# A change to a kernel

A Trainium2 kernel in Tile. Each change is traced through the code before it is run; then its result is given, and at the end why.

## The inputs

From the reference program:

~~~python
kernel_name = 'mk_flamingo_gated_d1_seqx_r2_7afba2'
~~~

The reference program's inputs, by name, type and shape:

~~~text
x: float32 [8, 512, 1024]
ctx_2048: float32 [8, 512, 1024]
mask_Bx1x2048_fk1: float32 [8, 1, 1024]
g_xattn: float32 [1]
g_ffn: float32 [1]
L0_xattn_Wq: float32 [512, 512]
L0_xattn_bq: float32 [512]
L0_xattn_Wk: float32 [512, 512]
L0_xattn_bk: float32 [512]
L0_xattn_Wv: float32 [512, 512]
L0_xattn_bv: float32 [512]
L0_ffn_input2: float32 [1024, 1024]
L0_ffn_scale: float32 []
L0_ffn_scale1: float32 []
~~~

## The kernel

This version passes the check below. Parts that the changes do not touch are left out, as marked.

~~~python
from contextlib import ExitStack
import concourse.bass as bass
import concourse.tile as tile
from concourse import mybir
from concourse.masks import make_identity
from concourse._compat import with_exitstack
F32 = mybir.dt.float32
FR = mybir.dt.float32r
BF = mybir.dt.bfloat16
I32 = mybir.dt.int32
AF = mybir.ActivationFunctionType
ALU = mybir.AluOpType
AX = mybir.AxisListType
PSUM = bass.MemoryType.PSUM
DRAM = bass.MemoryType.DRAM
NB, C, T, H, D = 8, 512, 1024, 16, 32
NG = 4
HG = 4
EPS = 1e-5
BIG = 1000.0
KS = 101
# ... lines 22 to 36 stand in the diff
    tc: tile.TileContext,
    x: bass.AP,
    src: bass.AP,
    mask: bass.AP,
    g_xattn: bass.AP,
    g_ffn: bass.AP,
    wqT: bass.AP,
    bq: bass.AP,
    wkT: bass.AP,
    bk: bass.AP,
    wvT: bass.AP,
    bv: bass.AP,
    in2: bass.AP,
# ... lines 50 to 52 left out
):
    nc = tc.nc
    isq = 1.0 / (D ** 0.5)
    ET = mybir.EngineType
    ctx.enter_context(tc.manual_schedule(engines={ET.PE, ET.Activation, ET.DVE, ET.Pool}))
    const = ctx.enter_context(tc.tile_pool(name="const", bufs=1))
    dram = ctx.enter_context(tc.tile_pool(name="dram", bufs=1, space=DRAM))
    qhd = [dram.tile([C, T], F32, name=f"qh{b}") for b in range(NB)]
    qld = [dram.tile([C, T], F32, name=f"ql{b}") for b in range(NB)]
    khd = [dram.tile([C, T], F32, name=f"kh{b}") for b in range(NB)]
    kld = [dram.tile([C, T], F32, name=f"kl{b}") for b in range(NB)]
    vd = [dram.tile([T, C], F32, name=f"v{b}") for b in range(NB)]
    mqd = dram.tile([NB, 5, T], F32, name="mqd")
    mkd = dram.tile([NB, 7, T], F32, name="mkd")
    msd = [dram.tile([H, 2, T], F32, name=f"ms{b}") for b in range(NB)]
    rsd = [dram.tile([H, T], F32, name=f"rs{b}") for b in range(NB)]
    rid = [dram.tile([H, T], F32, name=f"ri{b}") for b in range(NB)]
    ident = const.tile([128, 128], F32, name="ident")
    make_identity(nc, ident)
    identb = const.tile([128, 128], BF, name="identb")
    nc.vector.tensor_copy(identb, ident)
    ones = const.tile([128, D], F32, name="ones")
# ... lines 75 to 93 left out
    q2 = const.tile([128, T // 128, T], BF, name="q2")
    smc = const.tile([128, NB, T // 128], F32, name="smc")
    nc.sync.dma_start(out=smc, in_=mask.rearrange("b o (j p) -> p (b o) j", p=128))
    tm64 = const.tile([64, NB * 2, 32], F32, name="tm64")
    for i in range(HG):
# ... lines 99 to 103 left out
    def load_k(kt, b, h0, n):
        hs = khd[b][h0 * D:(h0 + n) * D, :].rearrange("(h d) t -> d h t", d=D)
        ls = kld[b][h0 * D:(h0 + n) * D, :].rearrange("(h d) t -> d h t", d=D)
        nc.sync.dma_start(out=kt[0:32, 0:n, :], in_=hs)
        nc.sync.dma_start(out=kt[32:64, 0:n, :], in_=hs)
        nc.sync.dma_start(out=kt[64:96, 0:n, :], in_=ls)
        nc.sync.dma_start(
            out=kt[96:103, 0:n, :], in_=mkd[b].unsqueeze(1).broadcast_to([7, n, T])
        )
    def load_q(qt, b, h0, n, t0, tn):
        hs = qhd[b][h0 * D:(h0 + n) * D, t0:t0 + tn].rearrange("(h d) t -> d h t", d=D)
        ls = qld[b][h0 * D:(h0 + n) * D, t0:t0 + tn].rearrange("(h d) t -> d h t", d=D)
        nc.sync.dma_start(out=qt[0:32, 0:n, :], in_=ls)
        nc.sync.dma_start(out=qt[32:64, 0:n, :], in_=hs)
        nc.sync.dma_start(out=qt[64:96, 0:n, :], in_=hs)
        nc.sync.dma_start(
            out=qt[96:101, 0:n, :],
            in_=mqd[b][:, t0:t0 + tn].unsqueeze(1).broadcast_to([5, n, tn]),
        )
    def quant0(y, t):
        nc.vector.tensor_scalar(
            t.bitcast(I32), y.bitcast(I32), 0x7F800000, None, ALU.bitwise_and
        )
        nc.vector.tensor_scalar(t, t, QSUB, RND, ALU.max, ALU.mult)
        nc.gpsimd.tensor_tensor(y, y, t, ALU.add)
    def quant1(y, t, q):
# ... lines 130 to 142 stand in the diff
        xc = {}
        tmb = {}
        xst = {}
        wt = {}
        bcol = {}
        def tm_load(b):
            t = tmp_.tile([128, T], F32, name="tmb")
            nc.sync.dma_start(out=t, in_=mask[b, 0].partition_broadcast(128))
            tmb[b] = t
        def prep_w(nm, w, s):
            hi = wp.tile([128, 4, C], FR, name=f"w{nm}h")
            lo = wp.tile([128, 4, C], FR, name=f"w{nm}l")
            for c in range(4):
                raw = stg.tile([128, C], F32, name="full")
                nc.sync.dma_start(out=raw, in_=w[bass.ts(c, 128), :])
                if s is not None:
                    nc.vector.tensor_scalar(raw, raw, s, None, ALU.mult)
                nc.scalar.copy(hi[:, c, :], raw)
                nc.vector.tensor_tensor(
                    lo[:, c, :], raw, hi[:, c, :].bitcast(F32), ALU.subtract
                )
            wt[nm] = (hi, lo)
        def prep_bias(nm, bb, s):
            t = wp.tile([128, 4], F32, name=f"b{nm}c")
            nc.sync.dma_start(out=t, in_=bb.rearrange("(o p) -> p o", p=128))
# ... lines 168 to 184 stand in the diff
            ve, r, u, nb = (w[:, i:i + 1] for i in range(4))
            g = nc.gpsimd
            g.tensor_scalar(ve, mv[:, 1:2], EPS, None, ALU.add)
            g.tensor_tensor(r, ve, nhalf, ALU.pow)
            g.tensor_tensor(u, r, r, ALU.mult)
            g.tensor_tensor(u, u, ve, ALU.mult)
            g.tensor_scalar(u, u, -0.5, 1.5, ALU.mult, ALU.add)
            g.tensor_tensor(r, r, u, ALU.mult)
            g.tensor_tensor(nb, r, mv[:, 0:1], ALU.mult)
# ... lines 194 to 215 stand in the diff
            cr = craw.tile([128, 512], F32, name="cr")
            nc.sync.dma_start(out=cr, in_=src[b, bass.ts(c, 128), bass.ts(h, 512)])
            cst[b, c, h] = cr
        def pc2(b, c, h):
            cr = cst[b, c, h]
            nc.gpsimd.tensor_tensor(cr, cr, tmb[b][:, bass.ts(h, 512)], ALU.mult)
        def pc3(b, c, h):
            t = xcp.tile([128, 2, 512], FR, name="xc")
            nc.scalar.copy(t[:, 0, :], cst[b, c, h])
            xc["c", b, c, h] = t
        def pc4(b, c, h):
            t = xc["c", b, c, h]
            nc.gpsimd.tensor_tensor(
                t[:, 1, :], cst[b, c, h], t[:, 0, :].bitcast(F32), ALU.subtract
            )
        def mask_rows():
            f = stg.tile([64, 4, 128], F32, name="full")
            m8 = f[:, 3, :]
            nc.sync.dma_start(out=m8, in_=mask.rearrange("b o (a c) -> (b o a) c", c=128))
            mr = ekp.tile([64, 12, 128], FR, name="ekt")
            nc.vector.tensor_scalar(f[:, 0, :], m8, BIG, -BIG, ALU.mult, ALU.add)
            nc.vector.tensor_scalar(f[:, 1, :], m8, -BIG, None, ALU.mult)
            nc.vector.tensor_scalar(f[:, 2, :], m8, -BIG, BIG, ALU.mult, ALU.add)
            for d, i in ((0, 0), (2, 1), (4, 1), (7, 2), (8, 2)):
                nc.vector.tensor_copy(mr[:, d, :], f[:, i, :])
            for d, s, i in ((1, 0, 0), (3, 2, 1), (9, 7, 2)):
                nc.vector.tensor_tensor(
                    mr[:, d, :], f[:, i, :], mr[:, s, :].bitcast(F32), ALU.subtract
# ... lines 244 to 249 left out
            for b in range(NB):
# ... lines 251 to 259 left out
        def q2a(k):
            w = ekp.tile([128, 2, T], F32, name="ekt")
# ... lines 262 to 265 left out
        def q2b(k):
            quant1(q2s[k][:, 0, :], q2s[k][:, 1, :], q2[:, k, :])
        PASSES = ((0, 0), (0, 1), (1, 0))
        def chain_mm(ch, ps, n0, n1):
            kind, b, o, h = ch
            for n in range(n0, n1):
                wi, xi = PASSES[n // 4]
                c = n % 4
                if kind == "v":
                    lhsT = xc["c", b, c, h][:, xi, bass.ts(o, 128)]
                    rhs = wt["v"][wi][:, c, :]
                else:
                    lhsT = wt[kind][wi][:, c, bass.ts(o, 128)]
                    rhs = xc["x" if kind == "q" else "c", b, c, h][:, xi, :]
                nc.tensor.matmul(
                    out=ps, lhsT=lhsT, rhs=rhs, start=(n == 0), stop=(n == 11)
                )
# ... lines 283 to 297 stand in the diff
                )
        def ev2(ch):
            hi = stg.tile([128, 512], FR, name="hi")
            nc.scalar.copy(hi, evs[ch][0])
            evs[ch].append(hi)
        def ev3(ch):
            kind, b, o, h = ch
            full, hi = evs.pop(ch)
            lo = stg.tile([128, 512], FR, name="lo")
            nc.gpsimd.tensor_tensor(lo, full, hi.bitcast(F32), ALU.subtract)
            dh, dl = (qhd, qld) if kind == "q" else (khd, kld)
            nc.sync.dma_start(
                out=dh[b][bass.ts(o, 128), bass.ts(h, 512)], in_=hi.bitcast(F32)
            )
            nc.sync.dma_start(
                out=dl[b][bass.ts(o, 128), bass.ts(h, 512)], in_=lo.bitcast(F32)
# ... lines 314 to 333 stand in the diff
                        nc.tensor.matmul(
                            out=ps[:, bass.ts(h, 512)],
                            lhsT=qt[0:KS, i, bass.ts(tt, 128)].bitcast(FR),
                            rhs=kt[0:KS, i, bass.ts(h, 512)].bitcast(FR),
# ... lines 338 to 386 stand in the diff
        def run(i):
# ... lines 388 to 480 stand in the diff
    p_m = ctx.enter_context(tc.tile_pool(name="p_m", bufs=1, space=PSUM))
    units = [(b, g, hf) for b in range(NB) for g in range(NG) for hf in range(2)]
    NU = len(units)
    NS = 8 * NU
    ktile = {}
    qtile = {}
    vt = {}
    xt = {}
    sched = {}
    def at(s, pos, fn):
        sched.setdefault((s, pos), []).append(fn)
    def run(s, pos):
        for fn in sched.pop((s, pos), ()):
            fn()
    def load_unit(u):
        b, g, hf = units[u]
        if hf == 0:
            kt = kp.tile([KM, HG, T], F32, name="kt")
            load_k(kt, b, g * HG, HG)
# ... lines 500 to 513 stand in the diff
        nc.sync.dma_start(out=t, in_=x[b, bass.ts(g, 128), :])
        xt[b, g] = t
    def load_v(b, j):
        t = vp.tile([128, C], F32, name="vt")
        nc.sync.dma_start(out=t, in_=vd[b][bass.ts(j, 128), :])
# ... lines 519 to 573 stand in the diff
    accs = {}
    rcs = {}
    def av_out(u):
        t = op_.tile([128, 512], F32, name="av_sb")
        nc.scalar.copy(t, avs_[u])
# ... lines 579 to 606 stand in the diff
            in_=rsd[b][g * HG:(g + 1) * HG, hs].rearrange("h (a c) -> h a c", c=32),
        )
        rcs[u] = r
    def sums2(u):
        b, g, hf = units[u]
        r = rcs[u]
        nc.vector.reciprocal(r, r)
        nc.vector.tensor_tensor(r, r, tm64[:, 2 * b + hf, :], ALU.mult)
        nc.sync.dma_start(
            out=rid[b][g * HG:(g + 1) * HG, bass.ts(hf, 512)].rearrange(
                "h (a c) -> h a c", c=32
            ),
            in_=r,
        )
        rec = op_.tile([128, 512], F32, name="rec")
        for i in range(HG):
            nc.sync.dma_start(
                out=rec[bass.ts(i, D), :],
                in_=rid[b][g * HG + i, bass.ts(hf, 512)].partition_broadcast(D),
            )
        rcs[u] = rec
    def resid0(u):
        t = avs_[u]
        nc.vector.tensor_tensor(t, t, rcs[u], ALU.mult)
    def resid1(u):
        b, g, hf = units[u]
        xs = xt[b, g][:, bass.ts(hf, 512)]
        nc.vector.tensor_tensor(xs, xs, avs_[u], ALU.add)
    def stat(u):
        b, g, hf = units[u]
        if hf == 0:
            bst[b, g] = smb.tile([128, 2, 6], F32, name="st2")
        nc.vector.bn_stats(bst[b, g][:, hf, :], xt[b, g][:, bass.ts(hf, 512)])
    def ln2a(b, g):
        mv = smb.tile([128, 2], F32, name="mv2")
        nc.vector.bn_aggr(mv, bst[b, g].rearrange("p a b -> p (a b)"))
        w = smb.tile([128, 3], F32, name="w2")
        ve, r, u = (w[:, i:i + 1] for i in range(3))
        e = nc.gpsimd
        e.tensor_scalar(ve, mv[:, 1:2], EPS, None, ALU.add)
        e.tensor_tensor(r, ve, nhalf, ALU.pow)
        e.tensor_tensor(u, r, r, ALU.mult)
        e.tensor_tensor(u, u, ve, ALU.mult)
        e.tensor_scalar(u, u, -0.5, 1.5, ALU.mult, ALU.add)
        e.tensor_tensor(r, r, u, ALU.mult)
        e.tensor_tensor(r, r, sc, ALU.mult)
        tails[b, g] = [mv, r]
    def ln2b(b, g):
        mv, r = tails[b, g]
        y = tp_.tile([128, T], F32, name="y")
        nc.vector.tensor_scalar(y, xt[b, g], mv[:, 0:1], r, ALU.subtract, ALU.mult)
        tails[b, g] = [y]
    def ln2q(b, g, z):
        if z == 0:
            tails[b, g].append(tp_.tile([128, T], F32, name="yt"))
        y, t = tails[b, g]
        if z == 0:
            nc.vector.tensor_scalar(
                t.bitcast(I32), y.bitcast(I32), 0x7F800000, None, ALU.bitwise_and
            )
        elif z == 1:
            nc.vector.tensor_scalar(t, t, QSUB, RND, ALU.max, ALU.mult)
        else:
            nc.gpsimd.tensor_tensor(y, y, t, ALU.add)
    def ln2c(b, g):
        q1 = tp_.tile([128, T], BF, name="q1")
        quant1(*tails[b, g], q1)
        tails[b, g] = q1
    def trq(b, g, k0):
        q1 = tails[b, g][0] if k0 else tails[b, g]
        if k0 == 0:
            tails[b, g] = (q1, p_m.tile([128, T], BF, name="ps_m"))
        ps = tails[b, g][1]
        for k in range(k0, k0 + 4):
            nc.tensor.transpose(ps[:, bass.ts(k, 128)], q1[:, bass.ts(k, 128)], identb)
    def trc(b, g):
        q1T = tp_.tile([128, 8, 128], BF, name="q1T")
        nc.scalar.copy(q1T.rearrange("p a b -> p (a b)"), tails[b, g][1])
        tails[b, g] = [q1T, None]
    def ffn(b, g, nh, k0):
        if k0 == 0:
            tails[b, g][1] = p_m.tile([128, 512], F32, name="ps_m")
        q1T, ps = tails[b, g]
        for k in range(k0, k0 + 2):
            nc.tensor.matmul(
                out=ps,
                lhsT=q1T[:, k, :],
                rhs=q2[:, k, bass.ts(nh, 512)],
                start=(k == 0),
                stop=(k == 7),
            )
    def fin(b, g, nh):
        o = op_.tile([128, 512], F32, name="o")
        nc.vector.scalar_tensor_tensor(
            o, tails[b, g][1], tf, xt[b, g][:, bass.ts(nh, 512)], ALU.mult, ALU.add
        )
        nc.sync.dma_start(out=out[b, bass.ts(g, 128), bass.ts(nh, 512)], in_=o)
    load_unit(0)
    load_unit(1)
    load_x(0, 0)
    for j in range(8):
        load_v(0, j)
    for u in range(NU):
# ... lines 710 to 768 stand in the diff
            if live:
                ps = p_qk.tile([128, 2, 512], F32, name="ps_qk")
                for i in range(2):
                    h = 2 * p + i
                    nc.tensor.matmul(
                        out=ps[:, i, :],
                        lhsT=ktile[b, g][0:KM, h, bass.ts(j, 128)].bitcast(FR),
                        rhs=qtile[u][0:KM, h, :].bitcast(FR),
                        start=True,
                        stop=True,
                    )
                P = pt.tile([128, 2, 512], F32, name="P")
# ... lines 781 to 800 stand in the diff
            for h in range(HG):
                nc.tensor.matmul(
                    out=avs_[u][bass.ts(h, D), :],
                    lhsT=vt[b, j][:, bass.ds((g * HG + h) * D, D)],
                    rhs=pts[h // 2][:, h % 2, :],
                    start=(j == 0),
                    stop=(j == 7),
                )
# ... lines 809 to 815 stand in the diff
            load_v(b + 1, j - 1)
        if live and g == 0 and hf == 0 and b > 0 and j == 0:
            load_v(b, 7)
_INS = [
    "x", "ctx_2048", "mask_Bx1x2048_fk1", "g_xattn", "g_ffn",
    "L0_xattn_Wq", "L0_xattn_bq", "L0_xattn_Wk", "L0_xattn_bk", "L0_xattn_Wv", "L0_xattn_bv",
    "L0_ffn_input2", "L0_ffn_scale", "L0_ffn_scale1",
]
_OUTS = [((8, 512, 1024), "float32")]
def kernel(**inputs):
    import numpy as _np
    import concourse.bacc as _bacc
# ... lines 828 to 832 left out
    for name in _INS:
        a = _np.asarray(inputs[name])
        if name in ("L0_xattn_Wq", "L0_xattn_Wk", "L0_xattn_Wv"):
            a = a.T
        a = _np.ascontiguousarray(a.reshape(1) if a.ndim == 0 else a)
        arrays[f"in_{name}_dram"] = a
        args.append(nc.dram_tensor(f"in_{name}_dram", a.shape, _mybir.dt.from_np(a.dtype), kind="ExternalInput").ap())
    for i, (shape, dtype) in enumerate(_OUTS):
        dt = _mybir.dt.from_np(_np.dtype(dtype))
        args.append(nc.dram_tensor(f"out_{i}_dram", shape, dt, kind="ExternalOutput").ap())
# ... lines 843 to 847 left out
~~~

## The check

Each version is built for the chip and then run in the instruction-level simulator with its race detector on. The run must end, and the outputs must be finite and agree with the reference within bounds. A version can fail by a data race, a semaphore race, a deadlock, NaN or inf, wrong values, a read of memory that it has not written, or a refusal by the build. The simulator fills memory that was never written with NaN and refuses most reads of bytes that still belong to an earlier tile. Tile gives a tile its slot at its first write; tiles of one tag take their slots in the order in which the code first writes them, while other ready work may be reordered; a deadlock over slots is found when the kernel is built.

## Change 1, to the kernel above

~~~diff
--- before.py
+++ after.py
@@ -22,15 +22,12 @@
 KM = 103
 RND = 1.5 * 2.0 ** 20
 QSUB = 2.0 ** -6
-EARLY = (2, 1, 2, 1)
-def n_early(b, g):
-    return 0 if b == NB - 1 else EARLY[g]
-def on_dve(n0, j, p):
-    if n0 == 2:
-        return j == 7
-    if n0 == 1:
-        return p == 1 and j in (4, 7)
-    return j in (4, 7) or (p == 1 and j == 2)
+EARLY = (4, 2, 0, 0)
+PAT = (2, 3, 3, 2, 3, 3, 2, 2)
+def early_tiles(b, i):
+    return 0 if b == NB - 1 else EARLY[i]
+def late_heads(b):
+    return [i for i in range(HG) if early_tiles(b, i) < 4]
 @with_exitstack
 def tile_gated_xattn_ffn(
     ctx: ExitStack,
@@ -130,13 +127,14 @@
         nc.vector.tensor_tensor(q, y, t, ALU.subtract)
     with ExitStack() as actx:
         wp = actx.enter_context(tc.tile_pool(name="w", bufs=1))
-        xraw = actx.enter_context(tc.tile_pool(name="xraw", bufs=2))
+        xraw = actx.enter_context(tc.tile_pool(name="xraw", bufs=5))
         craw = actx.enter_context(tc.tile_pool(name="craw", bufs=2))
         xcp = actx.enter_context(tc.tile_pool(name="xc", bufs=16))
         stg = actx.enter_context(tc.tile_pool(name="stg", bufs=2))
         tmp_ = actx.enter_context(tc.tile_pool(name="tmb", bufs=2))
         ekp = actx.enter_context(tc.tile_pool(name="ek", bufs=2))
-        junk = actx.enter_context(tc.tile_pool(name="junk", bufs=2))
+        junk = actx.enter_context(tc.tile_pool(name="junk", bufs=1))
+        vst = actx.enter_context(tc.tile_pool(name="vst", bufs=2))
         sm = actx.enter_context(tc.tile_pool(name="sma", bufs=2))
         pp = actx.enter_context(tc.tile_pool(name="pp", bufs=3, space=PSUM))
         pq = actx.enter_context(tc.tile_pool(name="pq", bufs=2, space=PSUM))
@@ -168,17 +166,16 @@
             if s is not None:
                 nc.vector.tensor_scalar(t, t, s, None, ALU.mult)
             bcol[nm] = t
-        def px_load(b, c):
-            xr = xraw.tile([128, T], F32, name="xr")
-            nc.sync.dma_start(out=xr, in_=x[b, bass.ts(c, 128), :])
-            xst[b, c] = [xr]
+        def px_load(b, c, h):
+            xr = xraw.tile([128, 512], F32, name="xr")
+            nc.sync.dma_start(out=xr, in_=x[b, bass.ts(c, 128), bass.ts(h, 512)])
+            xst[b, c, h] = xr
         def px1(b, c, h):
             if h == 0:
-                xst[b, c].append(sm.tile([128, 2, 6], F32, name="bst"))
-            xr, st = xst[b, c][0:2]
-            nc.vector.bn_stats(st[:, h, :], xr[:, bass.ts(h, 512)])
+                xst[b, c] = [sm.tile([128, 2, 6], F32, name="bst")]
+            nc.vector.bn_stats(xst[b, c][0][:, h, :], xst[b, c, h])
         def px2(b, c):
-            st = xst[b, c][1]
+            st = xst[b, c][0]
             mv = sm.tile([128, 2], F32, name="bmv")
             nc.vector.bn_aggr(mv, st.rearrange("p a b -> p (a b)"))
             w = sm.tile([128, 4], F32, name="bw")
@@ -194,22 +191,20 @@
             g.tensor_scalar(nb, nb, -1.0, 0.0, ALU.mult, ALU.add)
             xst[b, c] += [r, nb]
         def px3(b, c, h):
-            xr, _, r, nb = xst[b, c]
-            xs = xr[:, bass.ts(h, 512)]
+            xs = xst[b, c, h]
+            _, r, nb = xst[b, c]
             nc.scalar.activation(xs, xs, AF.Identity, bias=nb, scale=r)
         def px4(b, c, h):
-            xs = xst[b, c][0][:, bass.ts(h, 512)]
+            xs = xst[b, c, h]
             nc.gpsimd.tensor_tensor(xs, xs, tmb[b][:, bass.ts(h, 512)], ALU.mult)
         def px5(b, c, h):
-            xs = xst[b, c][0][:, bass.ts(h, 512)]
             t = xcp.tile([128, 2, 512], FR, name="xc")
-            nc.scalar.copy(t[:, 0, :], xs)
+            nc.scalar.copy(t[:, 0, :], xst[b, c, h])
             xc["x", b, c, h] = t
         def px6(b, c, h):
-            xs = xst[b, c][0][:, bass.ts(h, 512)]
             t = xc["x", b, c, h]
             nc.gpsimd.tensor_tensor(
-                t[:, 1, :], xs, t[:, 0, :].bitcast(F32), ALU.subtract
+                t[:, 1, :], xst[b, c, h], t[:, 0, :].bitcast(F32), ALU.subtract
             )
         cst = {}
         def pc1(b, c, h):
@@ -283,15 +278,16 @@
         evs = {}
         def ev1(ch, ps):
             kind, b, o, h = ch
-            full = stg.tile([128, 512], F32, name="full")
-            evs[ch] = [full]
             if kind == "v":
+                full = vst.tile([128, 512], F32, name="vfull")
                 j = 4 * h + o
                 nc.vector.scalar_tensor_tensor(
                     full, bvb, smc[:, b, j:j + 1], ps, ALU.mult, ALU.add
                 )
                 nc.sync.dma_start(out=vd[b][bass.ts(j, 128), :], in_=full)
             else:
+                full = stg.tile([128, 512], F32, name="full")
+                evs[ch] = [full]
                 nc.vector.scalar_tensor_tensor(
                     full, tmb[b][:, bass.ts(h, 512)], bcol[kind][:, o:o + 1], ps,
                     ALU.mult, ALU.add,
@@ -314,20 +310,25 @@
             )
         exq = []
         def early(b):
-            ld, tiles = {}, []
+            tiles = []
+            heads = [i for i in range(HG) if early_tiles(b, i) > 0]
+            cols = [
+                (i, 4 * hf + t)
+                for i in heads for hf in range(2) for t in range(early_tiles(b, i))
+            ]
+            nr = len(cols)
             for g in range(NG):
-                n = n_early(b, g)
-                if n == 0:
+                if nr == 0:
                     continue
                 box = {}
-                def load(b=b, g=g, n=n, box=box):
+                def load(g=g, box=box):
                     kt = ekp.tile([KM, 2, T], F32, name="ekt")
-                    load_k(kt, b, g * HG, n)
+                    load_k(kt, b, g * HG, len(heads))
                     qt = ekp.tile([KS, 2, T], F32, name="eqt")
-                    load_q(qt, b, g * HG, n, 0, T)
+                    load_q(qt, b, g * HG, len(heads), 0, T)
                     box["k"], box["q"] = kt, qt
-                    box["st"] = sm.tile([128, 2, n, 8], F32, name="est")
-                def tl(i, tt, b=b, g=g, n=n, box=box):
+                    box["st"] = sm.tile([128, 2, nr], F32, name="est")
+                def tl(n, i, tt, box=box):
                     kt, qt, st = box["k"], box["q"], box["st"]
                     ps = pp.tile([128, T], F32, name="pp")
                     for h in range(2):
@@ -338,49 +339,51 @@
                             start=True,
                             stop=True,
                         )
-                    nm = st[:, 0, i, tt:tt + 1]
+                    nm = st[:, 0, n:n + 1]
                     nc.vector.tensor_reduce(nm, ps, AX.X, ALU.max, negate=True)
                     def ex():
                         jk = junk.tile([128, T], BF, name="jk")
                         nc.scalar.activation(
-                            jk, ps, AF.Exp, bias=nm, accum_out=st[:, 1, i, tt:tt + 1]
+                            jk, ps, AF.Exp, bias=nm, accum_out=st[:, 1, n:n + 1]
                         )
                     exq.append(ex)
-                def fin1(n=n, box=box):
-                    st = box["st"]
+                def fin1(box=box):
                     tp = pp.tile([128, T], F32, name="pp")
                     for z in range(2):
                         nc.tensor.transpose(
-                            tp[0:n * 8, bass.ts(z, 128)],
-                            st[:, z].rearrange("p i t -> p (i t)"),
-                            ident,
+                            tp[0:nr, bass.ts(z, 128)], box["st"][:, z, :], ident
                         )
                     box["tp"] = tp
-                def fin2(b=b, g=g, n=n, box=box):
-                    tp, nr, h0 = box["tp"], n * 8, g * HG
-                    me = sm.tile([16, 2, 128], FR, name="emh")
+                def fin2(g=g, box=box):
+                    tp = box["tp"]
+                    me = vst.tile([16, 3, 128], FR, name="vfull")
                     nc.vector.tensor_copy(me[0:nr, 0, :], tp[0:nr, 0:128])
                     nc.vector.tensor_tensor(
                         me[0:nr, 1, :], tp[0:nr, 0:128], me[0:nr, 0, :].bitcast(F32), ALU.subtract
                     )
-                    rr = sm.tile([16, 128], F32, name="err")
-                    nc.vector.tensor_copy(rr[0:nr], tp[0:nr, 128:256])
-                    for i in range(n):
-                        nc.sync.dma_start(
-                            out=msd[b][h0 + i].rearrange("z (a c) -> a z c", c=128),
-                            in_=me[bass.ts(i, 8)].bitcast(F32),
-                        )
-                    nc.sync.dma_start(
-                        out=rsd[b][h0:h0 + n, :].rearrange("h (a c) -> (h a) c", c=128),
-                        in_=rr[0:nr],
-                    )
+                    me = me.bitcast(F32)
+                    nc.vector.tensor_copy(me[0:nr, 2, :], tp[0:nr, 128:256])
+                    r = 0
+                    for i in heads:
+                        h = g * HG + i
+                        n = early_tiles(b, i)
+                        for hf in range(2):
+                            t = slice(512 * hf, 512 * hf + 128 * n)
+                            nc.sync.dma_start(
+                                out=msd[b][h, :, t].rearrange("z (a c) -> a z c", c=128),
+                                in_=me[r:r + n, 0:2, :],
+                            )
+                            nc.sync.dma_start(
+                                out=rsd[b][h, t].rearrange("(a c) -> a c", c=128),
+                                in_=me[r:r + n, 2, :],
+                            )
+                            r += n
                 k0 = len(tiles)
-                ld.setdefault(max(0, k0 - 12), []).append(load)
-                for i in range(n):
-                    for tt in range(8):
-                        tiles.append((lambda i=i, tt=tt, tl=tl: tl(i, tt), None))
-                tiles[-1] = (tiles[-1][0], (fin1, fin2))
-            return ld, tiles
+                for n, (i, tt) in enumerate(cols):
+                    tiles.append([None, lambda n=n, i=i, tt=tt, tl=tl: tl(n, i, tt), None])
+                tiles[k0][0] = load
+                tiles[-1][2] = (fin1, fin2)
+            return tiles
         todo = {}
         def at(i, fn, *a):
             todo.setdefault(i, []).append((fn, a))
@@ -388,93 +391,88 @@
             for fn, a in todo.pop(i, ()):
                 fn(*a)
         tm_load(0)
-        px_load(0, 0)
-        px_load(0, 1)
-        prep_w("q", wqT, isq)
-        prep_bias("q", bq, isq)
         for c in range(4):
-            if c >= 2:
-                px_load(0, c)
-            px1(0, c, 0)
-            px1(0, c, 1)
-            px2(0, c)
-            for f in (px3, px4, px5, px6):
-                f(0, c, 0)
-                f(0, c, 1)
+            pc1(0, c, 0)
         prep_w("k", wkT, None)
         prep_bias("k", bk, None)
+        for c in range(4):
+            pc2(0, c, 0)
+            pc3(0, c, 0)
+            pc4(0, c, 0)
         prep_w("v", wvT, None)
         bvb = wp.tile([128, C], F32, name="bvb")
         nc.sync.dma_start(out=bvb, in_=bv.partition_broadcast(128))
-        for c in range(4):
-            for f in (pc1, pc2, pc3, pc4):
-                f(0, c, 0)
+        prep_w("q", wqT, isq)
+        prep_bias("q", bq, isq)
         NSUB = 72
+        LAG = 9
+        def plan_x(b, z):
+            for c in range(4):
+                y = z + 9 * c
+                for h in range(2):
+                    at(max(0, y - 6 + 3 * h), px_load, b, c, h)
+                    for d, f in ((0, px1), (7, px3), (8, px4), (13, px5), (14, px6)):
+                        at(y + d + 3 * h, f, b, c, h)
+                at(y + 4, px2, b, c)
+        def plan_c(b, h, z, w=6):
+            for c in range(4):
+                for d, f in ((0, pc1), (5, pc2), (7, pc3), (8, pc4)):
+                    at(z + w * c + d, f, b, c, h)
+        plan_c(0, 1, 0, 4)
+        plan_x(0, 3)
         for b in range(NB):
             z = b * NSUB
-            for c in range(4):
-                y = z + 5 * c
-                for d, f in ((0, pc1), (5, pc2), (7, pc3), (9, pc4)):
-                    at(y + d, f, b, c, 1)
             if b + 1 < NB:
-                at(z + 6, tm_load, b + 1)
-                for c in range(4):
-                    y = z + 16 + 8 * c
-                    at(y - 8, px_load, b + 1, c)
-                    for h in range(2):
-                        for d, f in ((0, px1), (6, px3), (8, px4), (11, px5), (13, px6)):
-                            at(y + d + h, f, b + 1, c, h)
-                    at(y + 2, px2, b + 1, c)
-                    y = z + 48 + 5 * c
-                    for d, f in ((-4, pc1), (0, pc2), (2, pc3), (4, pc4)):
-                        at(y + d, f, b + 1, c, 0)
+                at(z + 12, tm_load, b + 1)
+                plan_c(b + 1, 0, z + 21)
+                plan_c(b + 1, 1, z + 45)
+                plan_x(b + 1, z + NSUB - 3)
             if b == 0:
                 at(1, mask_rows)
                 for k in range(8):
-                    at(6 + 6 * k, q2a, k)
-                    at(12 + 6 * k, q2b, k)
+                    at(12 + 6 * k, q2a, k)
+                    at(18 + 6 * k, q2b, k)
+            tiles = early(b)
+            for n, (load, fn, fins) in enumerate(tiles):
+                q = n * NSUB * 2 // (3 * len(tiles)) if False else n
+                sub = z + NSUB + LAG + 3 * (n // 2) + 1 + n % 2
+                if load is not None:
+                    at(max(sub - 18, z + NSUB + 4), load)
+                def go(fn=fn, fins=fins, sub=sub):
+                    fn()
+                    at(sub + 1, exq.pop())
+                    if fins is not None:
+                        at(sub + 5, fins[0])
+                        at(sub + 6, fins[1])
+                at(sub, go)
         for b in range(NB):
-            chains = [("q", b, o, h) for h in range(2) for o in range(4)]
+            chains = []
             for h in range(2):
                 chains += [("k", b, o, h) for o in range(4)]
                 chains += [("v", b, o, h) for o in range(4)]
-            ld, tiles = early(b - 1) if b > 0 else ({}, [])
-            nx = 0
-            for f in ld.pop(0, ()):
-                f()
+            chains += [("q", b, o, h) for h in range(2) for o in range(4)]
             for i, ch in enumerate(chains):
                 ps = pq.tile([128, 512], F32, name="pq")
                 for k in range(3):
                     sub = b * NSUB + 3 * i + k
                     chain_mm(ch, ps, 4 * k, 4 * k + 4)
-                    want = -(-(3 * i + k + 1) * len(tiles) // NSUB)
-                    new = None
-                    if nx < want:
-                        for f in ld.pop(nx, ()):
-                            f()
-                        tiles[nx][0]()
-                        at(sub + 1, exq.pop())
-                        if tiles[nx][1] is not None:
-                            f1, f2 = tiles[nx][1]
-                            at(sub + 5, f1)
-                            at(sub + 6, f2)
-                        nx += 1
                     run(sub)
                 at(sub + 1, ev1, ch, ps)
                 if ch[0] != "v":
                     at(sub + 2, ev2, ch)
                     at(sub + 3, ev3, ch)
-        for i in range(NB * NSUB, NB * NSUB + 12):
+        for i in range(NB * NSUB, NB * NSUB + LAG + 12):
             run(i)
     kp = ctx.enter_context(tc.tile_pool(name="kst", bufs=2))
     qp_ = ctx.enter_context(tc.tile_pool(name="qst", bufs=3))
     vp = ctx.enter_context(tc.tile_pool(name="vp", bufs=9))
     pt = ctx.enter_context(tc.tile_pool(name="pt", bufs=8))
     ap_ = ctx.enter_context(tc.tile_pool(name="acc", bufs=2))
+    ap2 = ctx.enter_context(tc.tile_pool(name="acc2", bufs=1))
     tp_ = ctx.enter_context(tc.tile_pool(name="tail", bufs=1))
     xp = ctx.enter_context(tc.tile_pool(name="xp", bufs=2))
     op_ = ctx.enter_context(tc.tile_pool(name="ob", bufs=2))
-    smb = ctx.enter_context(tc.tile_pool(name="smb", bufs=4))
+    smb = ctx.enter_context(tc.tile_pool(name="smb", bufs=3))
     p_pre = ctx.enter_context(tc.tile_pool(name="p_pre", bufs=2, space=PSUM))
     p_qk = ctx.enter_context(tc.tile_pool(name="p_qk", bufs=2, space=PSUM))
     p_av = ctx.enter_context(tc.tile_pool(name="p_av", bufs=1, space=PSUM))
@@ -500,14 +498,6 @@
             ktile[b, g] = kt
         qt = qp_.tile([KM, HG, 512], F32, name="qt")
         load_q(qt, b, g * HG, HG, hf * 512, 512)
-        n = n_early(b, g)
-        if n:
-            nc.sync.dma_start(
-                out=qt[101:103, 0:n, :],
-                in_=msd[b][g * HG:g * HG + n, :, bass.ts(hf, 512)].rearrange(
-                    "h r t -> r h t"
-                ),
-            )
         qtile[u] = qt
     def load_x(b, g):
         t = xp.tile([128, T], F32, name="xt")
@@ -519,55 +509,58 @@
         vt[b, j] = t
     def pre_atoms(u):
         b, g, hf = units[u]
-        n0 = n_early(b, g)
-        n = HG - n0
+        late = late_heads(b)
+        cols = [(i, t) for i in late for t in range(early_tiles(b, i), 4)]
+        nr = len(cols)
         box = {}
-        def one(i, tt, sh):
+        def one(n, i, tt, sh):
             if "mx" not in box:
-                box["mx"] = smb.tile([128, n, 4, 2], F32, name="mx")
+                box["mx"] = smb.tile([128, nr, 2], F32, name="mx")
             ps = p_pre.tile([128, 512], F32, name="ps_pre")
             nc.tensor.matmul(
                 out=ps,
-                lhsT=qtile[u][0:KS, n0 + i, bass.ts(tt, 128)].bitcast(FR),
-                rhs=ktile[b, g][0:KS, n0 + i, bass.ts(sh, 512)].bitcast(FR),
+                lhsT=qtile[u][0:KS, i, bass.ts(tt, 128)].bitcast(FR),
+                rhs=ktile[b, g][0:KS, i, bass.ts(sh, 512)].bitcast(FR),
                 start=True,
                 stop=True,
             )
-            nc.vector.tensor_reduce(
-                box["mx"][:, i, tt, sh:sh + 1], ps, AX.X, ALU.max
-            )
+            nc.vector.tensor_reduce(box["mx"][:, n, sh:sh + 1], ps, AX.X, ALU.max)
         def fin0():
-            nm = smb.tile([128, n, 4], F32, name="nm")
+            nm = smb.tile([128, nr], F32, name="nm")
             nc.vector.tensor_reduce(nm, box["mx"], AX.X, ALU.max, negate=True)
             box["nm"] = nm
         def fin1():
-            nr = n * 4
             tp = p_pre.tile([128, 512], F32, name="ps_pre")
-            nc.tensor.transpose(
-                tp[0:nr, 0:128], box["nm"].rearrange("p i t -> p (i t)"), ident
-            )
+            nc.tensor.transpose(tp[0:nr, 0:128], box["nm"], ident)
+            box["tp"] = tp
+        def fin2():
+            tp = box["tp"]
             mh = smb.tile([16, 2, 128], FR, name="mh")
             nc.vector.tensor_copy(mh[0:nr, 0, :], tp[0:nr, 0:128])
             nc.vector.tensor_tensor(
                 mh[0:nr, 1, :], tp[0:nr, 0:128], mh[0:nr, 0, :].bitcast(F32), ALU.subtract
             )
-            for i in range(n):
-                h = g * HG + n0 + i
+            r = 0
+            for i in late:
+                n = 4 - early_tiles(b, i)
                 nc.sync.dma_start(
-                    out=msd[b][h, :, bass.ts(hf, 512)].rearrange("z (a c) -> a z c", c=128),
-                    in_=mh[bass.ts(i, 4)].bitcast(F32),
+                    out=msd[b][g * HG + i, :, 512 * (hf + 1) - 128 * n:512 * (hf + 1)].rearrange(
+                        "z (a c) -> a z c", c=128
+                    ),
+                    in_=mh[r:r + n].bitcast(F32),
                 )
+                r += n
             nc.sync.dma_start(
-                out=qtile[u][101:103, n0:HG, :],
-                in_=msd[b][g * HG + n0:(g + 1) * HG, :, bass.ts(hf, 512)].rearrange(
+                out=qtile[u][101:103, :, :],
+                in_=msd[b][g * HG:(g + 1) * HG, :, bass.ts(hf, 512)].rearrange(
                     "h r t -> r h t"
                 ),
             )
         atoms = [
-            lambda i=i, tt=tt, sh=sh: one(i, tt, sh)
-            for i in range(n) for tt in range(4) for sh in range(2)
+            lambda n=n, i=i, tt=tt, sh=sh: one(n, i, tt, sh)
+            for n, (i, tt) in enumerate(cols) for sh in range(2)
         ]
-        return atoms, fin0, fin1
+        return atoms, fin0, fin1, fin2
     tails = {}
     bst = {}
     avs_ = {}
@@ -579,28 +572,35 @@
         avs_[u] = t
     def sums0(u):
         b, g, hf = units[u]
-        n0 = n_early(b, g)
         ps = p_m.tile([128, 512], F32, name="ps_m")
-        for i in range(n0, HG):
+        for i in late_heads(b):
+            c0 = 128 * early_tiles(b, i)
             nc.tensor.matmul(
-                out=ps[bass.ts(i, D), :],
+                out=ps[bass.ts(i, D), c0:],
                 lhsT=ones,
-                rhs=accs[u][:, i - n0, :],
+                rhs=accs[u][0][:, i, c0:],
                 start=True,
                 stop=True,
             )
         rcs[u] = ps
     def sums1(u):
         b, g, hf = units[u]
-        n0 = n_early(b, g)
+        t = op_.tile([128, 512], F32, name="sm_sb")
+        late = late_heads(b)
+        if len(late) == HG:
+            nc.scalar.copy(t, rcs[u])
+        else:
+            c0 = 128 * early_tiles(b, 1)
+            nc.scalar.copy(t[D:2 * D, c0:], rcs[u][D:2 * D, c0:])
+            nc.scalar.copy(t[2 * D:, :], rcs[u][2 * D:, :])
+        for i in late:
+            c0 = 128 * early_tiles(b, i)
+            h = g * HG + i
+            nc.sync.dma_start(
+                out=rsd[b][h:h + 1, 512 * hf + c0:512 * (hf + 1)],
+                in_=t[i * D:i * D + 1, c0:],
+            )
         hs = bass.ts(hf, 512)
-        t = op_.tile([128, 512], F32, name="sm_sb")
-        for lo, hi in (((0, 4),) if n0 == 0 else ((1, 2), (2, 4)) if n0 == 1 else ((2, 4),)):
-            nc.scalar.copy(t[lo * D:hi * D, :], rcs[u][lo * D:hi * D, :])
-        for i in range(n0, HG):
-            nc.sync.dma_start(
-                out=rsd[b][g * HG + i:g * HG + i + 1, hs], in_=t[i * D:i * D + 1, :]
-            )
         r = smb.tile([64, 32], F32, name="r64")
         nc.sync.dma_start(
             out=r,
@@ -710,59 +710,64 @@
         b, g, hf = units[u]
         s0 = 8 * u
         e = s0 + 7
-        atoms, f0, f1 = pre_atoms(u)
+        atoms, f0, f1, f2 = pre_atoms(u)
         if u == 0:
             for a in atoms:
                 a()
             f0()
             f1()
+            f2()
         else:
             base = s0 - 12 if u > 1 else s0 - 8
-            cnt = s0 - 4 - base
-            for i, a in enumerate(atoms):
-                k = i * cnt * 3 // len(atoms)
-                at(base + k // 3, 1 + k % 3, a)
-            at(base + cnt, 1, f0)
-            at(base + cnt, 3, f1)
+            k = 0
+            if u == 1:
+                pat = [1 + len(atoms) // 4] * 4
+            elif len(atoms) == 20:
+                pat = PAT
+            else:
+                pat = [4] * 8
+            for q, m in enumerate(pat):
+                for i in range(m):
+                    if k < len(atoms):
+                        at(base + q, 1 + (2 * i + 1) * 3 // (2 * m), atoms[k])
+                        k += 1
+            at(s0 - 4, 1, f0)
+            at(s0 - 4, 3, f1)
+            at(s0 - 3, 1, f2)
         if u + 2 < NU:
             at(s0, 0, lambda u=u: load_unit(u + 2))
         if hf == 0:
-            at(s0 + 9, 0, lambda b=b, g=g: load_x(b, g))
+            at(s0 + 16, 0, lambda b=b, g=g: load_x(b, g))
         for d, pos, f in (
-            (1, 4, av_out), (2, 3, sums0), (3, 2, sums1), (6, 1, sums2),
-            (9, 1, resid0), (9, 2, resid1), (10, 1, stat),
+            (1, 4, av_out), (4, 3, sums0), (5, 2, sums1), (8, 4, sums2),
+            (13, 2, resid0), (14, 2, resid1), (15, 2, stat),
         ):
             at(e + d, pos, lambda f=f, u=u: f(u))
         if hf == 1:
             p = (b, g)
-            at(e + 10, 3, lambda p=p: ln2a(*p))
-            at(e + 12, 1, lambda p=p: ln2b(*p))
-            at(e + 12, 2, lambda p=p: ln2q(*p, 0))
-            at(e + 12, 3, lambda p=p: ln2q(*p, 1))
-            at(e + 12, 4, lambda p=p: ln2q(*p, 2))
-            at(e + 14, 3, lambda p=p: ln2c(*p))
-            at(e + 15, 2, lambda p=p: trq(*p, 0))
-            at(e + 15, 3, lambda p=p: trq(*p, 4))
-            at(e + 16, 1, lambda p=p: trc(*p))
-            for nh in range(2):
+            at(e + 15, 4, lambda p=p: ln2a(*p))
+            at(e + 17, 2, lambda p=p: ln2b(*p))
+            at(e + 18, 2, lambda p=p: ln2q(*p, 0))
+            at(e + 21, 4, lambda p=p: ln2q(*p, 1))
+            at(e + 21, 4, lambda p=p: ln2q(*p, 2))
+            at(e + 24, 2, lambda p=p: ln2c(*p))
+            at(e + 25, 3, lambda p=p: trq(*p, 0))
+            at(e + 26, 1, lambda p=p: trq(*p, 4))
+            at(e + 26, 3, lambda p=p: trc(*p))
+            for nh, q in ((0, 3 * (e + 29)), (1, 3 * (e + 30) + 2)):
                 for k in range(4):
-                    q = 3 * (e + 16) + 2 + 6 * nh + k
-                    if nh == 1:
-                        q += 9
-                    at(q // 3, 1 + q % 3, lambda p=p, nh=nh, k=k: ffn(*p, nh, 2 * k))
-                q = 3 * (e + 16) + 7 + 6 * nh + (9 if nh else 0)
-                at(q // 3, 1 + q % 3, lambda p=p, nh=nh: fin(*p, nh))
+                    at((q + k) // 3, 1 + (q + k) % 3, lambda p=p, nh=nh, k=k: ffn(*p, nh, 2 * k))
+                at((q + 4) // 3, 1 + (q + 4) % 3, lambda p=p, nh=nh: fin(*p, nh))
     pend = None
-    for s in range(NS + 32):
+    for s in range(NS + 36):
         u, j = divmod(s, 8)
         live = s < NS
         run(s, 0)
         new = None
         if live:
             b, g, hf = units[u]
-            n0 = n_early(b, g)
             if j == 0:
-                accs[u] = ap_.tile([128, HG - n0, 512], F32, name="acc")
+                accs[u] = [ap_.tile([128, HG, 512], F32, name="acc"), None]
                 first = {}
             pts = []
         for p in range(2):
@@ -781,20 +786,29 @@
                 nc.scalar.activation(P, ps, AF.Exp)
                 pts.append(P)
             run(s, 1 + p)
-        def adds(j, pts, n0, acc, first):
+        def adds(j, pts, b, acc, first):
             for p in range(2):
-                lo = max(n0, 2 * p)
-                hi = 2 * p + 2
-                if lo >= hi:
+                late = [i for i in (2 * p, 2 * p + 1) if early_tiles(b, i) < 4]
+                if not late:
                     continue
-                dst = acc[:, lo - n0:hi - n0, :]
-                sl = pts[p][:, lo - 2 * p:hi - 2 * p, :]
-                if j == 0:
+                lo, hi = late[0], 2 * p + 2
+                c0 = 128 * max(early_tiles(b, i) for i in late)
+                dst = acc[0][:, lo:hi, c0:]
+                sl = pts[p][:, lo - 2 * p:hi - 2 * p, c0:]
+                two = p == 1 or b == NB - 1
+                if j == 0 or (two and j == 4):
                     first[p] = sl
-                    continue
-                a = first[p] if j == 1 else dst
-                e = nc.vector if on_dve(n0, j, p) else nc.gpsimd
-                e.tensor_tensor(dst, a, sl, ALU.add)
+                elif j == 1:
+                    e = nc.vector if two else nc.gpsimd
+                    e.tensor_tensor(dst, first[p], sl, ALU.add)
+                elif two and j == 5:
+                    if acc[1] is None:
+                        acc[1] = ap2.tile([128, HG, 512], F32, name="acc2")
+                    d2 = acc[1][:, lo:hi, c0:]
+                    nc.vector.tensor_tensor(d2, first[p], sl, ALU.add)
+                    nc.gpsimd.tensor_tensor(dst, dst, d2, ALU.add)
+                else:
+                    nc.gpsimd.tensor_tensor(dst, dst, sl, ALU.add)
         def av(j, pts, u, b, g):
             if j == 0:
                 avs_[u] = p_av.tile([128, 512], F32, name="ps_av")
@@ -809,7 +823,7 @@
         if pend is not None:
             av(*pend[0])
             adds(*pend[1])
-        pend = ((j, pts, u, b, g), (j, pts, n0, accs[u], first)) if live else None
+        pend = ((j, pts, u, b, g), (j, pts, b, accs[u], first)) if live else None
         run(s, 3)
         run(s, 4)
         if live and g == NG - 1 and hf == 1 and b + 1 < NB and j > 0:
~~~

### Trace

1. Hunks in order.
- Constants: `EARLY = (4, 2, 0, 0)` is now indexed by head; new `PAT`, `late_heads`.
- Pools: `xraw` bufs 5 with half-width tiles, `junk` 1, new `vst` (tag `vfull`, bufs 2).
- `px*`: x is loaded per half into `xst[b, c, h]`.
- `ev1`: the v result goes to `vfull`.
- `early`: 12 columns per group; `me` comes from `vfull`; writes parts of `msd`, `rsd`.
- First-phase schedule: chain order k, v, k, v, q; `plan_x`, `plan_c`, `LAG = 9`.
- Second phase: `acc2` bufs 1, `smb` 3; `qt[101:103]` is loaded only in `fin2`.
- `pre_atoms`, `sums0`, `sums1`: column ranges by `early_tiles`.
- Tail offsets moved; `NS + 36` steps; `adds` split into two accumulators.

2. First-phase clock. Sub = 72b + 3i + k. Chains: k h0 at 0-11, v h0 12-23, k h1 24-35, v h1 36-47, q h0 48-59, q h1 60-71. `chain_mm` runs before `run(sub)`, and each call reads all four c. The last call is 3i+2.

3. Are inputs written before the first chain reads them?
- Batch 0, c h0 is prepared in the prologue. `plan_c(0, 1, 0, 4)` ends with `pc4` at 12+8 = 20, before 24.
- `plan_x(0, 3)`: y = 3, 12, 21, 30; `px6` for c=3 at 44 and 47, before 48 and 60.
- `plan_x(b+1, z+69)` in the frame of b+1: y = -3, 6, 15, 24; last `px6` at 38 and 41.
- `plan_c(b+1, 0, z+21)` ends at 47, `plan_c(b+1, 1, z+45)` at 71. All are in time.

4. Does tag `xc` (16 slots) overrun? Steady frame, live at 0: eight c tiles. `px5` allocates at y+13+3h: 10, 13, 19, 22 (live 12). c h0 is last read at 23 (live 8). Then 28 (x and c), 31, 34, 37, 40 (x and c), 46: eight more, live 16. c h1 is freed at 47 (12). `pc3` at 52, 58 (14), x h0 freed at 59, then 64, 70. Peak 16, equal to `bufs=16`. Batch 0: four c h0, `pc3` at 7, 11, 15, 19, `px5` at 16, 19 (10), freed to 6 at 23; 25, 28, 34, 37, 43, 46 and c at 28, 34, 40, 46 give 16 again.

5. `xraw`, 5 slots. Loads at y-6, y-3, held to y+14, y+17. In order: -9, -6, 0, 3, 9, 12, 18, 21; releases 11, 14, 20, 23, ... The load at 12 is the sixth and follows the release at 11; 18 follows 14; 21 follows 20. Batch 0 loads 0, 0, 6, 9, 15, 18 with the first release at 17: five slots suffice.

6. `craw`, 2 slots: the prologue issues four `pc1` loads, then `prep_w("k", ...)`, then `pc2..pc4`. Does this close a cycle? The third `cr` load, a `nc.sync.dma_start`, needs the slot of `cst[0,0,0]`, whose last reader is `pc4(0,0,0)` on Pool.
- `pc4` needs `pc3`'s `nc.scalar.copy`, which stands on Activation after `prep_w`'s `nc.scalar.copy(hi[:, c, :], raw)`; Activation is in `manual_schedule`.
- That copy needs `raw`, loaded by `nc.sync.dma_start` written after the third `cr` load.
- If the sync queue kept written order, this would be a cycle. `manual_schedule(engines={ET.PE, ET.Activation, ET.DVE, ET.Pool})` omits SP, so the ready `raw` load (tag `full`, a different tag) may be moved ahead of the blocked `cr` load. `raw` slots are freed by the Activation copy and the DVE subtract, neither of which depends on `craw`. The weights finish, `pc2..pc4` for c=0 run, the slot frees, and `cr` 3 lands before `pc2(0,2,0)` needs it. No cycle while SP is reorderable.
- Steady state: `pc1` every 6 subs, held 8 subs, at most 2 live. With w=4: loads 0, 4, 8; the load at 8 waits on `pc4` at 8, which depends only on `pc3` at 7.

7. `tmb`, 2 slots. `tm_load(b+1)` at z+12 needs `tmb[b-1]` free; its last reader is `ev1` of the last q chain, at z+0. First use is `pc2` at z+26.

8. Early tiles. `cols` has 2·4 + 2·2 = 12 entries, 48 tiles per batch, sub from z+82 to z+81+69+2 = z+152.
- First `load` at max(64, 76) = z+76. `ev3` of the last q chain runs at z+74, so `qhd`, `qld` are written first.
- For b=6 the last `fins[1]` is at 432+158 = 590, under 576+21 = 597. b=7 gives no tiles.
- Tag `ekt`, 2 slots, batch 0: `q2a(7)` at 54, `q2b` at 60, both before 76; `q2a(k+1)` and `q2b(k)` overlap two at a time. Group g loads at 82+18g-18 while group g-1 is live, two slots. Next batch loads at z+148, when only group 3 is live.
- `est`: allocated in group order, freed at `fin1` (z+103 for g=0); group 2 first writes at z+118.
- `pp`, 3 slots: tiles at 97, 98, 100, 101, with `ex` one sub later, `tp` at 103 to 104, tile at 103. Within `run(103)`, `go` comes first, then `fin1`; live 101 (ended 102), 103, `tp`. Within 3.
- `me` is [16, 3, 128] FR, 1.5 KiB, under the 2 KiB `vfull` size; rows 0:12 are written before the DMAs. Plane 2 is written through an F32 view and read only by DMA.

9. Coverage of `msd` and `rsd`. Head 0: early writes 4 tiles per half. Head 1: early writes tiles 0-1, late `fin2` writes `512*(hf+1)-256` onward, `sums1` writes `rsd` from c0 = 256. Heads 2, 3 are fully late. b=7 is all late. `qtile[u][101:103, :, :]` is then fully defined, written at s0-3, before use at s0.

10. Atoms. Late columns 2+4+4 = 10, 20 atoms; `PAT` sums to 20. b=7: 32 atoms, `[4]*8`. u=1: pat [6]·4 from base 0, steps 0-3, `f0` at 4. Position 1+(2i+1)·3//(2m): m=4, i=3 gives 3; m=6, i=5 gives 1+33//12 = 3. All positions are run. `load_unit(u)` stands at s0-16, before base.

11. `adds`. p=0, b<7: late [1], `acc[:,1:2,256:]`, matching `sums0`'s read at c0=256. p=1: j=0 hold, 1 write, 2-3 add, 4 hold, 5 `d2`, add, 6-7 add: all eight terms. `first = {}` is rebound at j=0 after `pend` captured the old one. `sums1` reads PSUM only where written, for b<7 at partition starts 32 and 64.

12. Tail slots, with e0 = 16k+7 and e = 16k+15.
- `xt` (2 slots): loaded at 16k+16, first read at 16k+21; last `fin` at q+4 = 3(e+32), step 16k+47, before the load of group k+2 at 16k+48. Group 0 is loaded twice; the unread prologue tile frees at once.
- `ps_m` (1 slot): `sums0` at steps ≡ 3 mod 8 pos 3, read at ≡ 4 pos 2. `trq` at 16k+40, `trc` 16k+41. `sums0` 43, `sums1` (44, 2). But ffn nh=0 begins at q = 3(e+29): step 16k+44, pos 1, before `sums1` at pos 2. PE's ffn waits for the slot; `sums1`'s Activation copy needs only `sums0`, earlier on PE. Between them on Activation stands the Exp for p=1, whose matmul is written after `run(s, 1)`, hence after `ffn` k=0 on PE.

13. Following that. At step 16k+44: p=0 matmuls, Exp, `run(s, 1)` with ffn k0=0 allocating `ps_m`; p=1 matmuls on PE after it; `nc.scalar.activation(P, ps, AF.Exp)` for p=1; then `run(s, 2)` with `sums1`. The `sums0` of unit u has 8u+11 = 16k+43, u = 2k+4, so it holds the single slot. The ffn matmul waits for `sums1`'s copy; the copy follows Exp p=1 on Activation; Exp waits for the p=1 matmul; that matmul follows the ffn matmul on PE. All four sit on manually scheduled engines. For k=0, step 44 is live and u=4 exists. `p_m` has `bufs=1` and both tiles are named `ps_m`, so the cycle is closed.

14. Weighing. The first phase closes, its one suspicion resting on SP staying reorderable. Step 13 gives a slot cycle on `ps_m` across PE and Activation on every schedule that keeps written order. The forecast is a deadlock, found at build.

Verdict before the run: it deadlocks (chance of passing: 7 in 100).

### Result

The version deadlocked.

~~~text
DeadlockException: Deadlock detected!
Tile xt_9735 (needed by I-9736, InstDMACopy from kernel.py::504) is waiting for a slot of tag 'xt' (without tag= or offset=, a tile's tag is its name) of pool 'xp' (bufs=2); all of that tag's slots are held by xt_8732, xt_9212.
Tile vt_10074 (needed by I-10075, InstDMACopy from kernel.py::508) is waiting for a slot of tag 'vt' (without tag= or offset=, a tile's tag is its name) of pool 'vp' (bufs=9); all of that tag's slots are held by vt_10050, vt_8180, vt_8182, vt_8184, vt_8186, vt_8188, vt_8190, vt_8192, vt_8194.
Tile kt_9737 (needed by I-9738, InstDMACopy from kernel.py::104) is waiting for a slot of tag 'kt' (without tag= or offset=, a tile's tag is its name) of pool 'kst' (bufs=2); all of that tag's slots are held by kt_8734, kt_9214.
Tile ps_m_9580 (needed by I-9581, InstMatmult from kernel.py::691) is waiting for a slot of tag 'ps_m' (without tag= or offset=, a tile's tag is its name) of pool 'p_m' (bufs=1); all of that tag's slots are held by ps_m_9568.
Tile qt_9742 (needed by I-9743, InstDMACopy from kernel.py::113) is waiting for a slot of tag 'qt' (without tag= or offset=, a tile's tag is its name) of pool 'qst' (bufs=3); all of that tag's slots are held by qt_8971, qt_9219, qt_9459.
If the tiles on a line above must be live at the same time, raise bufs= for their tag or give some of them another tag.
  line 857, in kernel: with _tile.TileContext(nc) as tc:
~~~

## Trying a fix

Step 13 found it. The message's `ps_m_9580`, wanted by the matmul I-9581, waits for the only slot of `p_m` (bufs=1), held by `ps_m_9568`, the tile of `sums0`. The `xt`, `kt`, `qt` and `vt` lines are later loads queued behind it. `sums1` must precede `ffn`.

~~~diff
--- before.py
+++ after.py
@@ -740,5 +740,5 @@
             at(s0 + 16, 0, lambda b=b, g=g: load_x(b, g))
         for d, pos, f in (
-            (1, 4, av_out), (4, 3, sums0), (5, 2, sums1), (8, 4, sums2),
+            (1, 4, av_out), (4, 3, sums0), (4, 4, sums1), (8, 4, sums2),
             (13, 2, resid0), (14, 2, resid1), (15, 2, stat),
         ):
~~~

With `sums1` at position 4 of step 8u+11, its copy is written before the `ffn` matmul at step 16k+44, position 1. The other `ps_m` lives stay apart: `trq` to `trc` spans 16k+40 to 16k+41, the two `ffn` halves end at 45 and 47, and the odd unit's `sums0` stands at 51. The copy depends only on work written earlier. The remaining risk is a wrong value or race that the deadlock hid. Chance of passing: 87 in 100.

The patched version passed the check.

The run confirms that the one moved offset removes the slot cycle and that the outputs agree with the reference; the patched version was not run on a chip. The patch cures the fault: the holder's last reader is now written before the next tile's first write. It gives up the change's gap between `sums0` and `sums1`: the copy now stands in the same step as its matmuls. Moving both `ffn` starts past `sums1` is another place to mend. No run tested a hunk alone.

## Why change 1 failed

The rule, from the one slot of `p_m` and from `manual_schedule`, is that the first write of a new `ps_m` tile must be written after the holder's last reader, if that reader stands on a queue that itself waits for work written behind the write.

In the original kernel `ffn` nh=0 and its `fin` ended at 16k+33, position 2, before `sums0` at position 3, and nh=1 began at 16k+36, after `sums1` at 16k+34.

On a chip. The build stops while the instructions are being ordered, so no program exists and nothing reaches a chip.

The trace in hindsight. Steps 12 and 13 decided it, and they hold.

Step 6 rested on a guess that SP, absent from `manual_schedule`, may move the `raw` load past the blocked `cr` load. Step 12 guessed that the unread prologue `xt` tile frees at once. The patched version keeps both places unchanged and passes, so neither stops the build or the simulator. The `xc` peak of 16 in step 4 is likewise unchanged there.

To carry over. When scheduled offsets move in a Tile kernel under `manual_schedule`, list for each tag the step and position of every first write and last read, and set each first write against the last read of the tile whose slot it takes, which with one slot is the tile before it. A first write placed before that last reader deadlocks if the reader waits on work queued behind the write.
